# A change to a kernel

A Trainium2 kernel in raw Bass for eight cores. Each change is traced through the code before it is run; then its result is given, and at the end why.

## The inputs

From the reference program:

~~~python
kernel_name = 'mk_sandwich_d1_jaxref_1024_862c37'
def setup_inputs(seed: int = 0):
    np.random.seed(seed)
    _w = jnp.asarray
    def _L0_attn_setup():
        import jax, jax.numpy as jnp
        import numpy as np
        B, T = (4, 4096)
        D_MODEL, N_HEADS = (1024, 16)
        N_SINKS, WINDOW = (4, 512)
        D_HEAD = D_MODEL // N_HEADS
        key = jax.random.key(seed)
        k1, k2, k3, k4, k5 = jax.random.split(key, 5)
        s = D_MODEL ** (-0.5)
        x = jax.random.normal(k1, (B, T, D_MODEL), dtype=jnp.float32)
        Wq = jax.random.normal(k2, (D_MODEL, D_MODEL), dtype=jnp.float32) * s
        Wk = jax.random.normal(k3, (D_MODEL, D_MODEL), dtype=jnp.float32) * s
        Wv = jax.random.normal(k4, (D_MODEL, D_MODEL), dtype=jnp.float32) * s
        Wo = jax.random.normal(k5, (D_MODEL, D_MODEL), dtype=jnp.float32) * s
        return {'x': x, 'Wq': Wq, 'Wk': Wk, 'Wv': Wv, 'Wo': Wo}
    _L0_attn_in = _L0_attn_setup()
    def _L0_ffn_setup():
        import jax, jax.numpy as jnp
        import numpy as np
        def _bitlinear(x, w_latent):
            scale = jax.lax.stop_gradient(jnp.clip(jnp.mean(jnp.abs(w_latent), axis=1, keepdims=True), 1e-05, None))
            tern = jnp.clip(jnp.round(w_latent / scale), -1.0, 1.0)
            w = w_latent + jax.lax.stop_gradient(tern - w_latent)
            return x @ (w * scale).T
        key = jax.random.key(seed)
        ks = jax.random.split(key, 6)
        dim, hidden, rank = (1024, 4096, 16)
        B, S = (4, 4096)
        x = jax.random.normal(ks[0], (B, S, dim), dtype=jnp.float32)
        w_fc = 0.02 * jax.random.normal(ks[1], (hidden, dim), dtype=jnp.float32)
        w_proj = 0.02 * jax.random.normal(ks[2], (dim, hidden), dtype=jnp.float32)
        u = 0.02 * jax.random.normal(ks[3], (hidden, rank), dtype=jnp.float32)
        v = 0.02 * jax.random.normal(ks[4], (rank, dim), dtype=jnp.float32)
        fast_b = jax.random.normal(ks[5], (rank, rank), dtype=jnp.float32)
        gate = jnp.float32(0.05)
        return {'x': x, 'fast_b': fast_b, 'w_fc': w_fc, 'w_proj': w_proj, 'u': u, 'v': v, 'gate': gate}
    _L0_ffn_in = _L0_ffn_setup()
    _d = {
        "L0_attn_x": _L0_attn_in["x"],
        "L0_attn_Wq": _L0_attn_in["Wq"],
        "L0_attn_Wk": _L0_attn_in["Wk"],
        "L0_attn_Wv": _L0_attn_in["Wv"],
        "L0_attn_Wo": _L0_attn_in["Wo"],
        "L0_ffn_fast_b": _L0_ffn_in["fast_b"],
        "L0_ffn_w_fc": _L0_ffn_in["w_fc"],
        "L0_ffn_w_proj": _L0_ffn_in["w_proj"],
        "L0_ffn_u": _L0_ffn_in["u"],
        "L0_ffn_v": _L0_ffn_in["v"],
        "L0_ffn_gate": _L0_ffn_in["gate"],
    }
    _x0 = _d["L0_attn_x"]
    _d["L0_attn_x"] = jax.random.normal(jax.random.fold_in(jax.random.key(seed), 1), (2, 16384, 1024), dtype=_x0.dtype)
    del _x0
    return _d
~~~

## The kernel

This version passes the check below. Parts that the changes do not touch are left out, as marked.

~~~python
import numpy as np
from contextlib import ExitStack
import concourse.bass as bass
import concourse.mybir as mybir
from concourse.bass_utils import run_bass_kernel_spmd
F32 = mybir.dt.float32
BF16 = mybir.dt.bfloat16
FP8 = mybir.dt.float8e4
AF = mybir.ActivationFunctionType
ALU = mybir.AluOpType
AX = mybir.AxisListType
B, T, D = 2, 16384, 1024
HF, R = 4096, 16
NH, DH, SINKS, WIN, CTX = 16, 64, 4, 512, 516
# ... lines 15 to 19 left out
TOK = NIN + NACT
EPS = 1e-5
NEG = -1.0e9
TT = 512
NTILE = TOK // TT
NSUB = TT // 128
NI = TOK // 128
ROWB = TOK - 256
DCN = D // 128
HCN = HF // 128
# ... lines 30 to 63 left out
STEP_D = {4: 0, 7: 1, 9: 2, 11: 3}
# ... lines 65 to 74 stand in the diff
    t_mw = DI("mw", [128, CTX])
# ... lines 76 to 83 left out
    t_wpj = DI("wpj", [D, HF])
    t_u = DI("u", [128, NFU * R])
    t_v = DI("v", [R, D])
# ... lines 87 to 92 stand in the diff
        s_fc = sbuf("Sfc", [128, DCN * HF], BF16)
        s_pj = sbuf("Spj", [128, HCN * D], FP8)
        hsc2 = sbuf("hsc2", [128, NFU], F32)
        oscb = sbuf("oscb", [128, D], F32)
        cvec = sbuf("cvecs", [128, 8], F32)
        identb = sbuf("identb", [128, 128], BF16)
        identf = sbuf("identf", [128, 128], F32)
        r2 = sbuf("r2", [128, HCN * TT], BF16)
        xnT = sbuf("xnT", [128, DCN * TT], BF16)
# ... lines 102 to 109 stand in the diff
        lv2 = sbuf("lv2", [128, NI], F32)
        rs1 = sbuf("rs1", [128, NI], F32)
        rs2 = sbuf("rs2", [128, NI], F32)
# ... lines 113 to 135 left out
        with ExitStack() as actx:
# ... lines 137 to 139 left out
            QA = asb("QA", [128, 256], BF16)
            QB = asb("QB", [128, DCN * NH], BF16)
            KS = asb("KS", [128, DCN * SINKS], BF16)
            VS = asb("VS", [SINKS, D], BF16)
# ... lines 144 to 160 left out
            with ExitStack() as kctx:
                ksb = lambda n, s, dt: kctx.enter_context(
                    nc.sbuf_tensor(n, s, dt))
                KT = ksb("KT", [128, 2 * WIN], BF16)
# ... lines 165 to 169 left out
        fcb = [octx.enter_context(nc.psum_tensor(f"fcb{i}", [128, 512], F32))
               for i in range(3)]
        pjp = octx.enter_context(nc.psum_tensor("pjp", [128, 1024], F32))
        xp = octx.enter_context(nc.psum_tensor("xp", [128, 1024], F32))
        pt = octx.enter_context(nc.psum_tensor("pt", [128, 1024], BF16))
        pjb = [pjp[:, 0:512], pjp[:, 512:1024]]
# ... lines 176 to 192 left out
        yy = xy[2:4]
# ... lines 194 to 197 left out
        xA = ctxT[:, 2 * D:4 * D].bitcast(F32)
# ... lines 199 to 204 stand in the diff
            return xne[i - 6] if i in (6, 7) else xn[i % 2][:]
        def turn_bank(i):
            return (pt[:] if i < NSUB else
                    (pjb[0].bitcast(BF16), pjb[1].bitcast(BF16), pt[:],
                     xb[0])[i - NSUB])
        sem = lambda n: octx.enter_context(nc.semaphore(n))
# ... lines 211 to 219 left out
        d_xs = [sem("d_xs0"), sem("d_xs1")]
        d_xt = [sem("d_xt0"), sem("d_xt1")]
        d_xr = [sem("d_xr0"), sem("d_xr1")]
        d_out = [sem("d_out0"), sem("d_out1")]
# ... lines 224 to 246 left out
        a_osc = sem("a_osc")
# ... lines 248 to 272 left out
        p_fc = sem("p_fc")
        a_rl = sem("a_rl")
        v_r2 = sem("v_r2")
        a_r2 = sem("a_r2")
        p_pj = sem("p_pj")
        v_x1 = sem("v_x1")
        a_x1 = sem("a_x1")
        v_xn = sem("v_xn")
# ... lines 281 to 283 left out
        v_y = sem("v_y")
        v_st = sem("v_st")
        v_y2 = sem("v_y2")
        a_y2 = sem("a_y2")
# ... lines 288 to 293 stand in the diff
        @block.sync
        def _(sync):
# ... lines 296 to 308 left out
            def wload(n):
                if n < NFU:
                    src = t_wfc[n * 128:(n + 1) * 128, :]
                else:
                    q, k = divmod(n - NFU, 4)
                    src = t_wpj[q * 128:(q + 1) * 128, k * D:(k + 1) * D]
                sync.dma_start(stg[SLOT[n]][:], src).then_inc(
                    d_stg[SLOT[n]], 16)
            def load(dst, i, landed):
# ... lines 318 to 330 left out
            def turn(i):
                s = i % NSUB
                sync.dma_start_transpose(
                    xnT3[:, :, s * 128:s * 128 + 128], xn_of(i)
                ).then_inc(d_xt[i % 2], 16)
            def after_norm1(i):
                if i >= NI:
                    return
                sync.wait_ge(v_xn, i + 1)
                if i % NSUB == 0:
                    sync.wait_ge(p_fc, HCN * (i // NSUB))
                turn(i)
                if i + 2 < NI:
                    load(xs[i % 2], i + 2, d_xs[i % 2])
            def after_norm2(i):
                sync.wait_ge(v_out, i + 1)
                sync.dma_start(t_out[i * 128:(i + 1) * 128, :], yy[i % 2][:]
# ... lines 348 to 353 stand in the diff
                    h = 4 * q + STEP_D[s]
                    sync.wait_ge(v_pn, h + 1)
                    if h > 0:
                        sync.wait_ge(p_o, h)
                    else:
                        sync.wait_ge(v_pad, 1)
                    sync.dma_start_transpose(
                        PT[:].rearrange("p (c t) -> p c t", t=128), Pb[:]
                    ).then_inc(d_pt, 16)
# ... lines 363 to 378 left out
            for m in range(NUNIT):
# ... lines 380 to 389 left out
                if m == USERS[8][-1]:
                    load(xs[1], 9, d_xs[1])
                if m == USERS[1][-1]:
# ... lines 393 to 417 stand in the diff
                sync.dma_start(t_out[TOK - 128:TOK, cols], yy[1][:, cols]
                               ).then_inc(d_out[1], 16)
            sync.wait_ge(d_out[0], 16 * (NI // 2))
            sync.wait_ge(d_out[1], 16 * (NI // 2) + 16)
        @block.gpsimd
        def _(gp):
            def rows(g):
                if g > 1:
                    gp.wait_ge(v_lnr, g - 1)
                gp.dma_start(crow[g % 2][0:GROWS[g], :],
                             t_ctx[g * 128:g * 128 + GROWS[g], :]
                             ).then_inc(d_row[g % 2], 16)
# ... lines 430 to 435 stand in the diff
                inst.then_inc(g_own, 1)
                gp.wait_ge(g_own, own[0])
            def group(g):
                gp.wait_ge(a_abs, GRP * g + GRP)
# ... lines 440 to 458 left out
                else:
# ... lines 460 to 470 left out
                    gp.tensor_scalar(nthr[:, q:q + 1], thr[:, q:q + 1], -1.0,
                                     None, ALU.mult).then_inc(g_thr, 1)
            gp.dma_start(identb[:], t_id[:, :]).then_inc(d_cst, 16)
            gp.wait_ge(d_us, 16)
# ... lines 475 to 486 stand in the diff
            weights(1, piece(t_wq, 0))
            for q in range(4):
                gp.wait_ge(p_k, 2 * q + 2)
                weights(3 * q + 2, piece(t_wv, q))
                gp.wait_ge(p_q, q + 1)
# ... lines 492 to 508 left out
        def _(te):
            def turn(i):
                te.wait_ge(v_xn, i + 1)
                if 0 < i < NSUB:
                    te.wait_ge(a_xt, i)
                if i == NSUB:
                    te.wait_ge(v_lr, NFU)
                if i == 2:
                    te.wait_ge(a_ut, 1)
                for dc in range(DCN):
                    tr = te.transpose(turn_bank(i)[:, dc * 128:dc * 128 + 128],
                                      xn_of(i)[:, dc * 128:dc * 128 + 128],
                                      identb[:])
                tr.then_inc(p_xt, 1)
# ... lines 523 to 534 left out
            def fc(j, hc):
# ... lines 536 to 540 left out
                elif j == 1:
                    if hc > 2 and hc % 2 == 1:
                        te.wait_ge(a_rl, n - 2)
                    elif hc > 2:
                        te.wait_ge(v_r2, hc // 2 - 1)
                elif n - 3 >= 2 * HCN:
# ... lines 547 to 552 stand in the diff
                        bank,
                        s_fc[:, dci * HF + hc * 128:dci * HF + hc * 128 + 128],
                        xnT[:, dci * TT:(dci + 1) * TT],
                        start=(dci == 0), stop=(dci == DCN - 1))
                mm.then_inc(p_fc, 1)
            def proj_part(i, half, lo, hi, dst):
                j, s = divmod(i, NSUB)
                for hc in range(lo, hi):
                    if s == 0 and half == 0 and j == 0:
                        te.wait_ge(a_r2, hc + 1)
# ... lines 563 to 570 stand in the diff
                                   hc * TT + s * 128 + 128],
                        spj_even[:, hc // 2, hc % 2,
# ... lines 573 to 575 left out
            def proj(i, half):
                n = 2 * i + half
                if i < NSUB:
                    if i > 1:
                        te.wait_ge(v_y, n - 3)
                    else:
                        te.wait_ge(a_rl, 2 * HCN)
                        te.wait_ge(v_r2, HCN // 2)
                    proj_part(i, 1, 0, HCN, pjb[i % 2]).then_inc(p_pj, 2)
# ... lines 585 to 590 stand in the diff
                if g > 0:
# ... lines 592 to 817 left out
            for n in range(NUNIT):
# ... lines 819 to 837 left out
                if n >= NFU + 16:
# ... lines 839 to 841 left out
                    mm = proj_part(m // 4, 0, m % 4 * 8, m % 4 * 8 + 8,
# ... lines 843 to 848 left out
            for j in range(NTILE):
                i = NSUB * j
                if j > 1:
                    rows_in(j)
                    for hc in range(HCN):
# ... lines 854 to 867 stand in the diff
            def settled(inst):
                own[0] += 1
                inst.then_inc(a_own, 1)
                sc.wait_ge(a_own, own[0])
# ... lines 872 to 875 left out
            def rstd1(i):
                sc.wait_ge(v_x1, i + 1)
                rstd(rs1[:, i:i + 1], lv1[:, i:i + 1],
                     mv1[:, 2 * i + 1:2 * i + 2]).then_inc(a_x1, 1)
            def rstd2(i):
                sc.wait_ge(v_y2, i + 1)
                rstd(rs2[:, i:i + 1], lv2[:, i:i + 1],
                     mv2[:, 2 * i + 1:2 * i + 2]).then_inc(a_y2, 1)
            def turned(i):
                s = i % NSUB
                sc.wait_ge(p_xt, i + 1)
                sc.activation(xnT3[:, :, s * 128:s * 128 + 128],
                              turn_bank(i).rearrange("p (c t) -> p c t",
                                                     t=128),
                              AF.Copy).then_inc(a_xt, 1)
            def relu(j, hc):
                n = HCN * j + hc
                if 1 < n < HCN + 2:
                    sc.wait_ge(a_r2, n - 1)
                elif HCN < n < 2 * HCN + 2 and hc % 2 == 0:
# ... lines 896 to 901 stand in the diff
                    sc.wait_ge(g_thr, hc // GRP + 1)
                sc.wait_ge(p_fc, n + 1)
                bank = late[hc % 3] if j == 1 else fcb[n % 3][:, 0:TT]
                scale = thr if j == 0 or (j == 1 and hc % 2 == 0) else hsc2
                sc.activation(rpp[n % 2][:], bank, AF.Relu,
                              scale=scale[:, hc:hc + 1]).then_inc(a_rl, 1)
            def square(j, hc):
# ... lines 909 to 920 left out
                sc.wait_ge(a_rl, HCN * j + hc + 1)
                sc.activation(squares(j)[:, hc * TT:(hc + 1) * TT],
                              rpp[hc % 2][:], AF.Square).then_inc(a_r2, 1)
            def second(hc):
# ... lines 925 to 930 stand in the diff
                              pt[:].rearrange("p (c t) -> p c t", t=128),
                              AF.Copy).then_inc(a_ev, 1)
            def abssum(n):
# ... lines 934 to 936 left out
                sc.activation(absd[:], stg[SLOT[n]][:], AF.Abs,
                              accum_out=wsum[:, n:n + 1],
                              saturate=False).then_inc(a_abs, 1)
# ... lines 940 to 1113 left out
                    ut_copy(n // GRP + 1)
# ... lines 1115 to 1143 stand in the diff
            settled(sc.activation(nmean[:, 1:2], nmean[:, 0:1], AF.Copy,
                                  scale=rs2[:, NI - 1:NI]))
            sc.activation(yy[1][:, 512:1024], yy[1][:, 512:1024], AF.Identity,
                          scale=rs2[:, NI - 1:NI],
                          bias=nmean[:, 1:2]).then_inc(a_half, 1)
# ... lines 1149 to 1154 stand in the diff
                ve.wait_ge(v_own, own[0])
# ... lines 1156 to 1183 left out
            def norm1(i):
                stats1(i)
                apply1(i)
            def scaled(i, half):
                n = 2 * i + half
                cols = slice(512 * half, 512 * half + 512)
                if half == 0 and i > 1:
                    ve.wait_ge(d_out[i % 2], 16 * (i // 2))
                if i < NSUB and half == 0:
                    src = held[i]
                    ve.wait_ge(p_early, i + 1)
                else:
                    src = pjb[i % 2] if i < NSUB else pjb[half]
                    ve.wait_ge(p_pj, n + 1)
# ... lines 1198 to 1210 stand in the diff
                                         mv2[:, 2 * i:2 * i + 1],
                                         rs2[:, i:i + 1],
                                         ALU.subtract, ALU.mult))
            def plus_x(i):
                ve.wait_ge(d_xr[i % 2], 16 * (i // 2 + 1)
                           + (16 if i == NI - 2 else 0))
                ve.tensor_tensor(yy[i % 2][:], yy[i % 2][:], xr[i % 2][:],
                                 ALU.add).then_inc(v_out, 1)
# ... lines 1219 to 1225 left out
            def last_rows(i):
# ... lines 1227 to 1235 left out
                for half in range(2):
                    cols = slice(512 * half, 512 * half + 512)
# ... lines 1238 to 1242 left out
            def square(j, hc):
                n = HCN * j + hc
                ve.wait_ge(a_rl, n + 1)
                if j == 1 and hc in (1, 29):
                    m = NFU if hc == 1 else NUNIT
                    for k in range(m - 3, m):
                        if k in BY_PE:
                            ve.wait_ge(p_un, EVAC[k])
                        else:
                            ve.wait_ge(d_tr[k % 3], TURN_AT[k])
                bank = late[hc % 3] if j == 1 else fcb[n % 3][:, 0:TT]
                ve.tensor_tensor(squares(j)[:, hc * TT:(hc + 1) * TT], bank,
                                 rpp[n % 2][:], ALU.mult).then_inc(v_r2, 1)
            def cut(n):
# ... lines 1257 to 1280 left out
                ve.scalar_tensor_tensor(dst, stg[SLOT[n]][:],
# ... lines 1282 to 1287 stand in the diff
                settled(ve.bn_stats(ast6[0:n, 6:12], src[:, 512:1024]))
                ve.bn_aggr(amv[0:n, 2 * g:2 * g + 2],
# ... lines 1290 to 1350 left out
            def attend_end(t):
                q, s = divmod(t - T_QUAD, QSTEPS)
                if 0 <= t < NG:
                    ln_end(t)
                elif 0 <= q < 4 and s in STEP_S:
                    weights_of(4 * q + STEP_S[s])
                elif t == T_NORM:
                    residual_end(0, yA, xA)
                elif t == T_NORM + 1:
                    residual_end(1, yB[:], xB)
            def attend(t):
                if 0 <= t < NG:
                    ln(t)
                elif T_QUAD <= t < T_LAST:
                    q, s = divmod(t - T_QUAD, QSTEPS)
                    if s in STEP_S:
                        scores(4 * q + STEP_S[s])
                elif t == T_LAST:
                    row_scores()
                elif t == T_NORM:
                    residual(0, yA)
                elif t == T_NORM + 1:
                    residual(1, yB[:])
# ... lines 1374 to 1395 left out
                    apply1(STATS[n])
# ... lines 1397 to 1451 stand in the diff
    x = np.ascontiguousarray(np.asarray(L0_attn_x, dtype=np.float32))
# ... lines 1453 to 1475 left out
    for core in range(8):
# ... lines 1477 to 1490 left out
        cs = np.arange(SINKS)[None, :]
# ... lines 1492 to 1504 left out
    for core in range(8):
# ... lines 1506 to 1513 left out
~~~

## The check

Each version is built for the chip and then run in the instruction-level simulator with its race detector on. The run must end, and the outputs must be finite and agree with the reference within bounds. A version can fail by a data race, a semaphore race, a deadlock, NaN or inf, wrong values, a read of memory that it has not written, or a refusal by the build. The simulator fills memory that was never written with NaN and refuses most reads of bytes that still belong to an earlier tile. The race detector takes semaphore waits and drains, with what follows from them, as order. Queue order serves between TensorE's matmuls and transposes, except in the row-tile case below; on another engine it does not order a compute instruction's write after an earlier compute instruction's read, whatever the distance. It also counts as data races, when nothing orders them, two engines on one PSUM bank and 32-partition quadrant, reads included; two matmuls from different row tiles of one tiling mode into one bank and quadrant; and two Pool instructions in which different Q7 cores both read or both write the same 16 partitions, the cores being counted from each operand's start partition. A wait on an engine's compute instruction covers its earlier compute instructions. Most reads of SBUF or PSUM bytes last written under another tensor's name are refused, padding included.

## Change 1, to the kernel above

~~~diff
--- before.py
+++ after.py
@@ -65,10 +65,28 @@
 STEP_O = {7: 0, 9: 1, 11: 2, 12: 3}
 def fc_step(j, hc):
     return 16 * (j - 2) + hc // 4 - 1
-def proj_step(j, s, half):
-    return 16 * (j - 2) + 7 + 2 * s + half
+def proj_step(j, k):
+    return 16 * (j - 2) + 7 + k
+NPROD = 7
+SUM_AD, ONLY_A, SUM_AB, DIF_BD, ONLY_D, SUM_CD, DIF_CA = range(NPROD)
+COMBOS = [(ALU.add, (0, 0), (1, 1)),
+          (ALU.subtract, (0, 1), (1, 1)),
+          (None, (1, 1), None),
+          (ALU.add, (1, 0), (1, 1)),
+          (ALU.subtract, (1, 0), (0, 0)),
+          (None, (0, 0), None),
+          (ALU.add, (0, 0), (0, 1))]
+STAGED = [(0, 1), (1, 1), (0, 2), (2, 1), (3, 1), (4, 1), (4, 2)]
+NSTAGE = 5
+NRING = 3
+STEP_AFTER = {1: 0, 3: 1, 4: 2, 6: 3, 8: 4, 10: 5, 11: 6, 13: 7}
+def product(j, p):
+    return NPROD * (j - 2) + p
+def groups_to(j, p, pr):
+    return 2 * product(j, p) + pr + 1
 def build_nc():
-    nc = bass.Bass("TRN2", target_bir_lowering=False)
+    nc = bass.Bass("TRN2", target_bir_lowering=False,
+                   dynamic_dma_scratch_size=8192)
     DI = lambda n, s: nc.dram_tensor(n, s, F32, kind="ExternalInput")
     t_x = DI("x", [TOK, D])
     t_ctx = DI("ctx", [CN, D])
@@ -87,6 +105,7 @@
     t_fbT = DI("fbT", [R, R])
     t_gate = DI("gate", [R, 1])
     t_xa = nc.dram_tensor("xa", [NACT, D], F32, kind="Internal")
+    t_bc = nc.dram_tensor("bc", [NPROD * 128, HF * 2], FP8, kind="Internal")
     t_out = nc.dram_tensor("out", [TOK, D], F32, kind="ExternalOutput")
     with ExitStack() as octx:
         sbuf = lambda n, s, dt: octx.enter_context(nc.sbuf_tensor(n, s, dt))
@@ -102,8 +121,9 @@
         xs = [sbuf(f"xs{i}", [128, D], F32) for i in range(2)]
         xn = [sbuf(f"xn{i}", [128, D], BF16) for i in range(2)]
         rpp = [sbuf(f"rpp{i}", [128, TT], F32) for i in range(2)]
+        c21 = [sbuf(f"c21{i}", [128, 512], F32) for i in range(2)]
         st6 = sbuf("st6", [128, 12], F32)
-        s2 = sbuf("s2", [128, 12], F32)
+        s2 = sbuf("s2", [128, 24], F32)
         mv1 = sbuf("mv1", [128, 2 * NI], F32)
         mv2 = sbuf("mv2", [128, 2 * NI], F32)
         lv1 = sbuf("lv1", [128, NI], F32)
@@ -199,6 +219,24 @@
         xB = wsl[0][0:1, :].bitcast(F32)
         spj_pair = s_pj[:].bitcast(BF16).rearrange("p (c o) -> p c o", o=D)
         spj_even = s_pj[:].rearrange("p (c o e) -> p c e o", o=D, e=2)
+        quarter = lambda ap: ap.rearrange("p (c o) -> p c o", o=512)
+        ring = [quarter(s_pj[:, k * 2 * HF:(k + 1) * 2 * HF])
+                for k in range(NRING)]
+        xsl = s_pj[:, NRING * 2 * HF:].bitcast(BF16).rearrange(
+            "p (c t) -> p c t", t=256)
+        stage = [quarter(xnT[:].bitcast(FP8))] + [
+            quarter(r2[:, k * HF:(k + 1) * HF].bitcast(FP8))
+            for k in range(4)]
+        r4 = r2[:].rearrange("p (c e t) -> p c e t", e=2, t=TT)
+        qa, qb = r4[:, :, 0, 0:256], r4[:, :, 1, 0:256]
+        qc, qd = r4[:, :, 0, 256:512], r4[:, :, 1, 256:512]
+        pair = lambda pr: slice(pr * 128, pr * 128 + 128)
+        low, high = slice(0, 512), slice(512, 1024)
+        t22 = rpp
+        sixth = pt[:].bitcast(F32)
+        pbank = [pjb[0], pjb[1], sixth, fcb[0][:], fcb[1][:], fcb[2][:],
+                 pjb[0], pjb[1], fcb[0][:], fcb[1][:], fcb[2][:], sixth,
+                 pjb[0], pjb[1]]
         def squares(j):
             return r2b if j == 1 else r2
         def xn_of(i):
@@ -288,6 +326,25 @@
         v_out = sem("v_out")
         v_nm = sem("v_nm")
         a_half = sem("a_half")
+        v_bc = sem("v_bc")
+        a_bc = sem("a_bc")
+        d_st = [sem(f"d_st{i}") for i in range(NSTAGE)]
+        d_ring = [sem(f"d_ring{i}") for i in range(NRING)]
+        v_xs = sem("v_xs")
+        v_xab = sem("v_xab")
+        v_bd = sem("v_bd")
+        v_xcd = sem("v_xcd")
+        v_ca = sem("v_ca")
+        p_pr = sem("p_pr")
+        a_m1 = sem("a_m1")
+        a_m3 = sem("a_m3")
+        a_m4 = sem("a_m4")
+        v_t11 = sem("v_t11")
+        v_t22 = sem("v_t22")
+        v_c12 = sem("v_c12")
+        v_c22 = sem("v_c22")
+        v_c21 = sem("v_c21")
+        v_y21 = sem("v_y21")
         v_own = sem("v_own")
         a_own = sem("a_own")
         block = octx.enter_context(nc.Block())
@@ -348,6 +405,19 @@
                                ).then_inc(d_out[i % 2], 16)
                 if i + 2 < NI:
                     load(xr[i % 2], i + 2, d_xr[i % 2])
+            def combined(j, p):
+                m = product(j, p)
+                if m >= NPROD * (NTILE - 2):
+                    return
+                if m < NPROD:
+                    sync.wait_ge(d_st[STAGED[m][0]], 16 * STAGED[m][1])
+                if m >= NRING:
+                    sync.wait_ge(p_pr, 2 * (m - NRING) + 2)
+                p = m % NPROD
+                sync.dma_start(s_pj[:, (m % NRING) * 2 * HF:
+                                    (m % NRING + 1) * 2 * HF],
+                               t_bc[p * 128:(p + 1) * 128, :]
+                               ).then_inc(d_ring[m % NRING], 16)
             def attend(t):
                 q, s = divmod(t - T_QUAD, QSTEPS)
                 if 0 <= q < 4 and s in STEP_D:
@@ -393,25 +463,45 @@
                     load(xr[1], 1, d_xr[1])
                 if m == USERS[0][-1]:
                     load(xr[0], 0, d_xr[0])
-            for j in range(NTILE):
+            for i in range(NSUB):
+                if i < 2:
+                    sync.wait_ge(v_xn, 2 * NSUB + i + 1)
+                    load(xs[i], 10 + i, d_xs[i])
+                after_norm2(i)
+            sync.wait_ge(p_fc, 2 * HCN)
+            sync.wait_ge(d_st[0], 32)
+            turn(8)
+            turn(9)
+            for s in range(NSUB):
+                if s < 3:
+                    after_norm2(NSUB + s)
+                if s < 2:
+                    after_norm1(10 + s)
+            for j in range(2, NTILE):
                 i = NSUB * j
-                if j > 1:
-                    attend(fc_step(j, 3))
-                if j > 0:
+                attend(fc_step(j, 3))
+                if j == 2:
                     after_norm2(i - 1)
-                if j > 1:
-                    for hc in range(7, HCN, 4):
-                        attend(fc_step(j, hc))
-                for s in range(NSUB):
-                    if j > 0 and s < 3:
-                        after_norm1(i + 4 + s)
-                        if s == 2:
-                            after_norm1(i + 7)
-                    if j > 1:
-                        attend(proj_step(j, s, 0))
-                        attend(proj_step(j, s, 1))
-                    if s < 3:
-                        after_norm2(i + s)
+                    sync.wait_ge(p_pj, 4 * NSUB)
+                    sync.wait_ge(v_bc, 5)
+                    sync.wait_ge(a_bc, 2)
+                    for p in range(NRING):
+                        combined(2, p)
+                else:
+                    after_norm2(i - 2)
+                    after_norm2(i - 1)
+                for hc in range(7, HCN, 4):
+                    attend(fc_step(j, hc))
+                for g in range(2 * NPROD):
+                    if g in (0, 1, 3, 6):
+                        after_norm1(i + 4 + (0, 1, 3, 6).index(g))
+                    if g % 2 == 1:
+                        combined(j, g // 2 + NRING)
+                    if g in STEP_AFTER:
+                        attend(proj_step(j, STEP_AFTER[g]))
+                    if g in (9, 10):
+                        after_norm2(i + g - 9)
+            after_norm2(NI - 2)
             for half in range(2):
                 cols = slice(512 * half, 512 * half + 512)
                 sync.wait_ge(v_out, NI + half)
@@ -430,6 +520,11 @@
             def weights(m, src):
                 gp.dma_start(wsl[m % 2][:], src).then_inc(d_wt[m % 2], 16)
             piece = lambda t, q: t[q * 128:(q + 1) * 128, :]
+            def combined(p):
+                k = STAGED[p][0]
+                src = (xnT[:] if k == 0 else r2[:, (k - 1) * HF:k * HF])
+                gp.dma_start(t_bc[p * 128:(p + 1) * 128, :],
+                             src.bitcast(FP8)).then_inc(d_st[k], 16)
             own = [0]
             def settled(inst):
                 own[0] += 1
@@ -475,12 +570,26 @@
             gp.wait_ge(d_cv, 16)
             for g in range((NFU + NPU) // GRP):
                 group(g)
+            gp.wait_ge(v_bc, 1)
+            combined(SUM_AD)
+            gp.wait_ge(a_bc, 1)
+            combined(SUM_AB)
+            gp.wait_ge(v_bc, 2)
+            combined(ONLY_A)
+            gp.wait_ge(a_bc, 2)
+            combined(SUM_CD)
+            gp.wait_ge(v_bc, 3)
+            combined(DIF_BD)
+            gp.wait_ge(v_bc, 4)
+            combined(ONLY_D)
             gp.wait_ge(p_pj, 4 * NSUB)
             rows(0)
             rows(1)
             gp.dma_start(mask[:], t_mw[:, :]).then_inc(d_msk, 16)
             gp.dma_start(msB[:], t_ms[:, :]).then_inc(d_msk, 16)
             weights(0, piece(t_wk, 0))
+            gp.wait_ge(v_bc, 5)
+            combined(DIF_CA)
             for g in range(2, NG):
                 rows(g)
             gp.wait_ge(v_lnr, NG)
@@ -547,6 +656,11 @@
                     te.wait_ge(v_r2, n - 2 - 3 * HCN // 2)
                 if j == 2 and hc < 3:
                     te.wait_ge((v_y, a_osc, v_y)[hc], (7, 2, 5)[hc])
+                elif j > 2 and hc < 3 and n % 3 < 2:
+                    te.wait_ge(a_m4, 2 * (j - 3) + n % 3 + 1)
+                    te.wait_ge(v_t11, 6 * (j - 3) + n % 3 + 5)
+                elif j > 2 and hc < 3:
+                    te.wait_ge(v_c21, 2 * (j - 3) + 1)
                 bank = late[hc % 3] if j == 1 else fcb[n % 3][:, 0:TT]
                 for dci in range(DCN):
                     mm = te.matmul(
@@ -563,8 +677,6 @@
                     elif s == 0 and half == 0 and j == 1:
                         te.wait_ge(a_r2, HCN + HCN // 2)
                         te.wait_ge(v_r2, HCN // 2)
-                    elif s == 0 and half == 0:
-                        te.wait_ge(v_r2, HCN * (j - 2) + HCN // 2 + hc + 1)
                     mm = te.matmul(
                         dst,
                         squares(j)[:, hc * TT + s * 128:
@@ -585,6 +697,42 @@
                     return
                 te.wait_ge(v_y, n - 1)
                 proj_part(i, half, 0, HCN, pjb[half]).then_inc(p_pj, 1)
+            def prod(j, p, pr):
+                m = product(j, p)
+                lhs = (xsl, qa, xsl, qb, qd, xsl, qc)[p]
+                if pr == 0:
+                    te.wait_ge(d_ring[m % NRING], 16 * (m // NRING + 1))
+                if p == SUM_AD:
+                    if j == 2:
+                        te.wait_ge(v_y, 4 * NSUB)
+                    else:
+                        te.wait_ge(v_c22, 2 * (j - 3) + pr + 1)
+                elif p == ONLY_A:
+                    if pr == 0 and j > 2:
+                        te.wait_ge(v_c21, 2 * (j - 3) + 2)
+                elif p == SUM_AB:
+                    te.wait_ge(v_xab, 2 * (j - 2) + pr + 1)
+                elif p == DIF_BD:
+                    te.wait_ge(v_bd, 2 * (j - 2) + pr + 1)
+                    te.wait_ge(a_m1, 2 * (j - 2) + pr + 1)
+                elif p == ONLY_D and pr == 0:
+                    te.wait_ge(a_m3, 2 * (j - 2) + 2)
+                    te.wait_ge(v_t22, 4 * (j - 2) + 2)
+                elif p == ONLY_D:
+                    te.wait_ge(v_t11, 6 * (j - 2) + 1)
+                elif p == SUM_CD:
+                    te.wait_ge(v_xcd, 2 * (j - 2) + pr + 1)
+                    te.wait_ge(v_t11, 6 * (j - 2) + 2)
+                else:
+                    te.wait_ge(v_ca, 2 * (j - 2) + pr + 1)
+                    te.wait_ge(v_t11, 6 * (j - 2) + pr + 3)
+                for c in range(HCN // 2):
+                    if p == SUM_AD and pr == 0 and c % 2 == 0:
+                        te.wait_ge(v_xs, 8 * (j - 2) + c // 2 + 1)
+                    mm = te.matmul(pbank[2 * p + pr], lhs[:, c, pair(pr)],
+                                   ring[m % NRING][:, c, :],
+                                   start=(c == 0), stop=(c == HCN // 2 - 1))
+                mm.then_inc(p_pr, 1)
             def ut(g):
                 te.wait_ge(g_us, g + 1)
                 te.wait_ge(a_xt, NSUB if g > 0 else 2)
@@ -854,14 +1002,14 @@
                         fc(j, hc)
                         if hc % 4 == 3:
                             attend(fc_step(j, hc))
-                for s in range(NSUB):
+                    for g in range(2 * NPROD):
+                        prod(j, *divmod(g, 2))
+                        if g in STEP_AFTER:
+                            attend(proj_step(j, STEP_AFTER[g]))
+                for s in range(NSUB if j < 2 else 0):
                     if j > 0:
                         proj(i + s, 0)
-                    if j > 1:
-                        attend(proj_step(j, s, 0))
                     proj(i + s, 1)
-                    if j > 1:
-                        attend(proj_step(j, s, 1))
         @block.scalar
         def _(sc):
             own = [0]
@@ -896,6 +1044,8 @@
                     sc.wait_ge(a_r2, n - hc // 2 if j == 1 else 3 * HCN // 2)
                 elif j == 1 and n > HCN:
                     sc.wait_ge(v_r2, hc // 2)
+                elif j > 2 and hc < 2:
+                    sc.wait_ge(v_c22, 2 * (j - 3) + hc + 1)
                 elif n > 2 * HCN:
                     sc.wait_ge(v_r2, n - 1 - 3 * HCN // 2)
                 if j == 0 and hc % GRP == 0:
@@ -925,6 +1075,39 @@
                 relu(1, hc)
                 if hc % 2 == 0:
                     square(1, hc)
+            def combine(p, blk):
+                _, (e, h), _ = COMBOS[p]
+                k, turns = STAGED[p]
+                if turns == 2:
+                    sc.wait_ge(d_st[k], 16)
+                if k > 0:
+                    sc.wait_ge(p_pj, 2 * NSUB)
+                cs = slice(4 * blk, 4 * blk + 4)
+                cp = sc.activation(stage[k][:, cs, :],
+                                   spj_even[:, cs, e,
+                                            h * 512:h * 512 + 512], AF.Copy,
+                                   saturate=False)
+                if blk == 3:
+                    cp.then_inc(a_bc, 1)
+            def first_part(j, pr):
+                i = NSUB * j + pr
+                if pr == 0:
+                    sc.wait_ge(v_r2, HCN * (j - 2) + HCN // 2 + HCN)
+                sc.wait_ge(d_out[i % 2], 16 * (i // 2))
+                sc.wait_ge(p_pr, groups_to(j, SUM_AD, pr))
+                sc.activation(yy[pr][:, low], pbank[pr], AF.Copy)
+                sc.activation(t22[pr][:], pbank[pr], AF.Copy
+                              ).then_inc(a_m1, 1)
+            def copy_12(j, pr):
+                sc.wait_ge(p_pr, groups_to(j, ONLY_A, pr))
+                sc.activation(yy[pr][:, high], pbank[2 * ONLY_A + pr],
+                              AF.Copy).then_inc(a_m3, 1)
+            def copy_21(j, pr):
+                if j > 2:
+                    sc.wait_ge(v_y21, 2 * (j - 3) + pr + 1)
+                sc.wait_ge(p_pr, groups_to(j, ONLY_D, pr))
+                sc.activation(c21[pr][:], pbank[2 * ONLY_D + pr],
+                              AF.Copy).then_inc(a_m4, 1)
             def evac(n):
                 sc.wait_ge(p_un, EVAC[n])
                 sc.activation(sfc3[:, :, n * 128:n * 128 + 128],
@@ -1115,29 +1298,51 @@
             out_scale(1)
             for hc in LATE:
                 second(hc)
-            for j in range(NTILE):
+            rstd1(8)
+            rstd2(0)
+            rstd1(9)
+            rstd2(1)
+            rstd2(2)
+            combine(SUM_AB, 0)
+            combine(SUM_AB, 1)
+            rstd2(3)
+            combine(SUM_AB, 2)
+            combine(SUM_AB, 3)
+            rstd2(4)
+            combine(SUM_CD, 0)
+            combine(SUM_CD, 1)
+            rstd1(10)
+            rstd2(5)
+            combine(SUM_CD, 2)
+            combine(SUM_CD, 3)
+            rstd1(11)
+            rstd2(6)
+            for j in range(2, NTILE):
                 i = NSUB * j
-                more = 0 < j < NTILE - 1
-                if j == 1:
-                    rstd2(i - 1)
-                if j > 1:
-                    for hc in range(HCN):
-                        relu(j, hc)
-                        if hc == 3:
-                            rstd2(i - 1)
-                        if hc % 4 == 3:
-                            attend(fc_step(j, hc))
-                for s in range(NSUB):
-                    if more and s < 3:
-                        rstd1(i + 4 + s)
-                        if s == 2:
-                            rstd1(i + 7)
-                    if j > 1:
-                        attend(proj_step(j, s, 0))
-                    if s < 3:
-                        rstd2(i + s)
-                    if j > 1:
-                        attend(proj_step(j, s, 1))
+                more = j < NTILE - 1
+                for hc in range(HCN):
+                    relu(j, hc)
+                    if hc == 3:
+                        rstd2(i - 1)
+                    if hc % 4 == 3:
+                        attend(fc_step(j, hc))
+                if more:
+                    rstd1(i + 4)
+                for g in range(2 * NPROD):
+                    if g < 2:
+                        first_part(j, g)
+                    elif g // 2 == ONLY_A:
+                        copy_12(j, g % 2)
+                    elif g // 2 == ONLY_D:
+                        copy_21(j, g % 2)
+                    if g in STEP_AFTER:
+                        attend(proj_step(j, STEP_AFTER[g]))
+                    if more and g in (1, 3, 6):
+                        rstd1(i + 5 + (1, 3, 6).index(g))
+                    if g in (8, 9):
+                        rstd2(i + g - 8)
+                    if g == 12:
+                        rstd2(i + 2)
             rstd2(NI - 1)
             sc.wait_ge(a_y2, NI)
             sc.wait_ge(v_nm, 1)
@@ -1149,6 +1354,7 @@
         @block.vector
         def _(ve):
             own = [0]
+            stats_made = [0]
             def settled(inst):
                 own[0] += 1
                 inst.then_inc(v_own, 1)
@@ -1198,13 +1404,20 @@
                 ve.tensor_tensor(yy[i % 2][:, cols], src, oscb[:, cols],
                                  ALU.mult).then_inc(v_y, 1)
                 ve.wait_ge(v_y, n + 1)
-                if half == 0 and i > 0:
-                    ve.wait_ge(v_y2, i)
-                ve.bn_stats(s2[:, 6 * half:6 * half + 6],
-                            yy[i % 2][:, cols]).then_inc(v_st, 1)
+                stat(i, half)
+            def stat(i, half):
+                if i > 1:
+                    ve.wait_ge(v_y2, i - 1)
+                at = 12 * (i % 2) + 6 * half
+                stats_made[0] += 1
+                ve.bn_stats(s2[:, at:at + 6],
+                            yy[i % 2][:, 512 * half:512 * half + 512]
+                            ).then_inc(v_st, 1)
             def stats2(i):
-                ve.wait_ge(v_st, 2 * i + 2)
-                ve.bn_aggr(mv2[:, 2 * i:2 * i + 2], s2[:]).then_inc(v_y2, 1)
+                ve.wait_ge(v_st, stats_made[0])
+                ve.bn_aggr(mv2[:, 2 * i:2 * i + 2],
+                           s2[:, 12 * (i % 2):12 * (i % 2) + 12]
+                           ).then_inc(v_y2, 1)
             def norm2(i):
                 ve.wait_ge(a_y2, i + 1)
                 settled(ve.tensor_scalar(yy[i % 2][:], yy[i % 2][:],
@@ -1282,6 +1495,111 @@
                                         thr[:, c:c + 1], below[n % 2][:],
                                         ALU.is_gt, ALU.subtract,
                                         saturate=sat).then_inc(v_ab, 1)
+            def combine(p, blk):
+                op, (e0, h0), (e1, h1) = COMBOS[p]
+                k, turns = STAGED[p]
+                if p == SUM_AD:
+                    ve.wait_ge(p_fc, 2 * HCN)
+                else:
+                    ve.wait_ge(p_pj, 2 * NSUB)
+                if turns == 2:
+                    ve.wait_ge(d_st[k], 16)
+                cs = slice(4 * blk, 4 * blk + 4)
+                made = ve.tensor_tensor(
+                    stage[k][:, cs, :],
+                    spj_even[:, cs, e0, h0 * 512:h0 * 512 + 512],
+                    spj_even[:, cs, e1, h1 * 512:h1 * 512 + 512], op,
+                    saturate=False)
+                if blk == (2 if p == DIF_CA else 3):
+                    made.then_inc(v_bc, 1)
+            def sum_ad(j, blk):
+                if j == 2 and blk == 0:
+                    ve.wait_ge(a_bc, 2)
+                    ve.wait_ge(p_pj, 4 * NSUB)
+                c = slice(2 * blk, 2 * blk + 2)
+                ve.wait_ge(v_r2, HCN * (j - 2) + HCN // 2 + 4 * blk + 4)
+                ve.tensor_tensor(xsl[:, c, :], qa[:, c, :], qd[:, c, :],
+                                 ALU.add).then_inc(v_xs, 1)
+            def sum_ab(j, pr):
+                t = pair(pr)
+                ve.wait_ge(p_pr, groups_to(j, SUM_AD, pr))
+                ve.tensor_tensor(xsl[:, :, t], qa[:, :, t], qb[:, :, t],
+                                 ALU.add).then_inc(v_xab, 1)
+            def dif_bd(j, pr):
+                t = pair(pr)
+                ve.tensor_tensor(qb[:, :, t], qb[:, :, t], qd[:, :, t],
+                                 ALU.subtract).then_inc(v_bd, 1)
+            def sum_cd(j, pr):
+                t = pair(pr)
+                ve.wait_ge(p_pr, groups_to(j, SUM_AB, pr))
+                ve.tensor_tensor(xsl[:, :, t], qc[:, :, t], qd[:, :, t],
+                                 ALU.add).then_inc(v_xcd, 1)
+            def dif_ca(j, pr):
+                t = pair(pr)
+                ve.tensor_tensor(qc[:, :, t], qc[:, :, t], qa[:, :, t],
+                                 ALU.subtract).then_inc(v_ca, 1)
+            def add_12(j, pr):
+                ve.wait_ge(a_m3, 2 * (j - 2) + pr + 1)
+                ve.wait_ge(p_pr, groups_to(j, SUM_AB, pr))
+                ve.tensor_tensor(yy[pr][:, high], yy[pr][:, high],
+                                 pbank[2 * SUM_AB + pr], ALU.add
+                                 ).then_inc(v_c12, 1)
+            def add_11(j, pr, p):
+                k = (SUM_AB, DIF_BD, ONLY_D).index(p)
+                if k == 0:
+                    ve.wait_ge(a_m1, 2 * (j - 2) + pr + 1)
+                else:
+                    ve.wait_ge(v_t11, 6 * (j - 2) + 2 * k + pr - 1)
+                ve.wait_ge(p_pr, groups_to(j, p, pr))
+                ve.tensor_tensor(yy[pr][:, low], yy[pr][:, low],
+                                 pbank[2 * p + pr],
+                                 ALU.subtract if k == 0 else ALU.add
+                                 ).then_inc(v_t11, 1)
+            def add_22(j, pr, p):
+                k = (ONLY_A, SUM_CD).index(p)
+                if k == 0:
+                    ve.wait_ge(a_m1, 2 * (j - 2) + pr + 1)
+                else:
+                    ve.wait_ge(v_t22, 4 * (j - 2) + pr + 1)
+                ve.wait_ge(p_pr, groups_to(j, p, pr))
+                ve.tensor_tensor(t22[pr][:], t22[pr][:], pbank[2 * p + pr],
+                                 ALU.add if k == 0 else ALU.subtract
+                                 ).then_inc(v_t22, 1)
+            def add_21(j, pr):
+                ve.wait_ge(a_m4, 2 * (j - 2) + pr + 1)
+                ve.tensor_tensor(c21[pr][:], c21[pr][:],
+                                 pbank[2 * SUM_CD + pr], ALU.add
+                                 ).then_inc(v_c21, 1)
+            def y12(j, pr):
+                ve.wait_ge(v_c12, 2 * (j - 2) + pr + 1)
+                settled(ve.tensor_tensor(yy[pr][:, high], yy[pr][:, high],
+                                         oscb[:, high], ALU.mult))
+                stat(NSUB * j + pr, 1)
+            def y11(j, pr):
+                ve.wait_ge(v_t11, 6 * (j - 2) + pr + 5)
+                settled(ve.tensor_tensor(yy[pr][:, low], yy[pr][:, low],
+                                         oscb[:, low], ALU.mult))
+                stat(NSUB * j + pr, 0)
+            def y22(j, pr):
+                i = NSUB * j + 2 + pr
+                ve.wait_ge(d_out[i % 2], 16 * (i // 2))
+                ve.wait_ge(v_t22, 4 * (j - 2) + pr + 3)
+                ve.wait_ge(p_pr, groups_to(j, DIF_CA, pr))
+                ve.tensor_tensor(yy[pr][:, high], t22[pr][:],
+                                 pbank[2 * DIF_CA + pr], ALU.add
+                                 ).then_inc(v_c22, 1)
+                ve.wait_ge(v_c22, 2 * (j - 2) + pr + 1)
+                settled(ve.tensor_tensor(yy[pr][:, high], yy[pr][:, high],
+                                         oscb[:, high], ALU.mult))
+                stat(i, 1)
+            def y21(j, pr):
+                i = NSUB * j + 2 + pr
+                ve.wait_ge(d_out[i % 2], 16 * (i // 2))
+                ve.wait_ge(v_c21, 2 * (j - 2) + pr + 1)
+                ve.tensor_tensor(yy[pr][:, low], c21[pr][:], oscb[:, low],
+                                 ALU.mult).then_inc(v_y21, 1)
+                ve.wait_ge(v_y21, 2 * (j - 2) + pr + 1)
+                stat(i, 0)
             def stats(g, src):
                 n = src.shape[0]
                 ve.bn_stats(ast6[0:n, 0:6], src[:, 0:512])
@@ -1397,55 +1715,116 @@
             for hc in LATE:
                 if hc % 2 == 1:
                     square(1, hc)
-            for j in range(NTILE):
+            ve.wait_ge(a_osc, 2)
+            for i in range(NSUB):
+                scaled(i, 0)
+                if i < 2:
+                    norm1(8 + i)
+                scaled(i, 1)
+                stats2(i)
+                if i < 2:
+                    combine(SUM_AD, 2 * i)
+                    combine(SUM_AD, 2 * i + 1)
+                norm2(i)
+                plus_x(i)
+            made = [(p, b) for p in (ONLY_A, DIF_BD, ONLY_D) for b in range(4)]
+            made.append((DIF_CA, 3))
+            for i in range(NSUB, 2 * NSUB):
+                scaled(i, 0)
+                for p, b in made[:2]:
+                    combine(p, b)
+                made = made[2:]
+                if i in (5, 6):
+                    norm1(5 + i)
+                if i < 2 * NSUB - 1:
+                    scaled(i, 1)
+                    stats2(i)
+                    for p, b in made[:2]:
+                        combine(p, b)
+                    made = made[2:]
+                    norm2(i)
+                    plus_x(i)
+            for j in range(2, NTILE):
                 i = NSUB * j
-                more = 0 < j < NTILE - 1
-                if j == 1:
-                    scaled(i - 1, 1)
-                    stats2(i - 1)
-                    norm2(i - 1)
-                    plus_x(i - 1)
-                if j > 1:
-                    for hc in range(HCN):
-                        square(j, hc)
-                        if hc % 4 == 0 and hc > 0:
-                            attend_end(fc_step(j, hc - 1))
-                        if hc == 1:
-                            scaled(i - 1, 1)
-                        elif hc == 2:
-                            stats2(i - 1)
-                        elif hc == 4:
-                            norm2(i - 1)
-                        elif hc == 5:
-                            plus_x(i - 1)
-                        if hc % 4 == 3:
-                            attend(fc_step(j, hc))
-                for s in range(NSUB):
-                    if j == 0 and s == 0:
-                        ve.wait_ge(a_osc, 2)
-                        scaled(0, 0)
-                    if more and s < 3:
-                        norm1(i + 4 + s)
-                        if s == 2:
-                            norm1(i + 7)
-                    if j > 0 or s > 0:
-                        scaled(i + s, 0)
-                    if j > 1 and s == 0:
-                        attend_end(fc_step(j, HCN - 1))
-                    if j > 1:
-                        attend(proj_step(j, s, 0))
-                        attend_end(proj_step(j, s, 0))
-                    if s < 3:
-                        scaled(i + s, 1)
-                        stats2(i + s)
-                    if j > 1:
-                        attend(proj_step(j, s, 1))
-                        attend_end(proj_step(j, s, 1))
-                    if s < 3:
-                        norm2(i + s)
-                        plus_x(i + s)
-            scaled(NI - 1, 1)
+                more = j < NTILE - 1
+                if j > 2:
+                    y22(j - 1, 1)
+                    y21(j - 1, 1)
+                for hc in range(HCN):
+                    if j == 2 and hc % 8 == 0:
+                        k, turns = 1 + hc // 8, 2 if hc == 24 else 1
+                        ve.wait_ge(d_st[k], 16 * turns)
+                    square(j, hc)
+                    if hc % 4 == 0 and hc > 0:
+                        attend_end(fc_step(j, hc - 1))
+                    if hc == 0 and j > 2:
+                        attend(proj_step(j - 1, 7))
+                        stats2(i - 1)
+                    elif hc == 0:
+                        scaled(i - 1, 1)
+                        stats2(i - 1)
+                    elif hc == 1 and j > 2:
+                        attend_end(proj_step(j - 1, 7))
+                        norm2(i - 2)
+                    elif hc == 2 and j > 2:
+                        plus_x(i - 2)
+                    elif hc == 4:
+                        norm2(i - 1)
+                    elif hc == 5:
+                        plus_x(i - 1)
+                    if j == 2 and hc in (1, 2, 3):
+                        combine(DIF_CA, hc - 1)
+                    if hc % 4 == 3:
+                        sum_ad(j, hc // 4)
+                        attend(fc_step(j, hc))
+                if more:
+                    norm1(i + 4)
+                attend_end(fc_step(j, HCN - 1))
+                for g in range(2 * NPROD):
+                    p, pr = divmod(g, 2)
+                    if p == SUM_AD:
+                        sum_ab(j, pr)
+                    elif p == ONLY_A:
+                        add_22(j, pr, p)
+                        if pr == 1:
+                            dif_bd(j, 0)
+                            dif_bd(j, 1)
+                    elif p == SUM_AB:
+                        add_12(j, pr)
+                        add_11(j, pr, p)
+                        sum_cd(j, pr)
+                    elif p == DIF_BD:
+                        add_11(j, pr, p)
+                        dif_ca(j, pr)
+                        y12(j, pr)
+                    elif p == ONLY_D:
+                        add_11(j, pr, p)
+                        y11(j, pr)
+                        stats2(i + pr)
+                        if pr == 1:
+                            norm2(i)
+                            plus_x(i)
+                    elif p == SUM_CD:
+                        add_22(j, pr, p)
+                        add_21(j, pr)
+                        if pr == 0:
+                            norm2(i + 1)
+                            plus_x(i + 1)
+                    elif pr == 0:
+                        y22(j, 0)
+                        y21(j, 0)
+                        stats2(i + 2)
+                    if g in STEP_AFTER and g < 13:
+                        attend(proj_step(j, STEP_AFTER[g]))
+                    if more and g in (1, 3, 6):
+                        norm1(i + 5 + (1, 3, 6).index(g))
+                    if g in STEP_AFTER and g < 13:
+                        attend_end(proj_step(j, STEP_AFTER[g]))
+            y22(NTILE - 1, 1)
+            y21(NTILE - 1, 1)
             stats2(NI - 1)
+            norm2(NI - 2)
+            plus_x(NI - 2)
             last_rows(NI - 1)
     return nc
 def _stage_inputs(L0_attn_x, Wq, Wk, Wv, Wo, fast_b, w_fc, w_proj, u, v, gate):
~~~

### Trace

1. Hunks, in order.
- Constants: seven products, a ring of three weight slots, five staging areas, `STEP_AFTER`; scratch set to 8192.
- New DRAM tensor `t_bc`; new SBUF `c21`; `s2` doubled to 24 columns.
- Views: `ring`, `xsl` over `s_pj`; `stage` over `xnT` and `r2`; `qa`..`qd` over `r2`; `sixth` over `pt`; `pbank`.
- New semaphores.
- SP: `combined` loads and reordered stores and loads. Pool: stores of staged weights to `t_bc`.
- TensorE: new `fc` waits, `prod`. ScalarE: `combine`, `first_part`, `copy_12`, `copy_21`. VectorE: `combine`, sums and differences, output adds, `stat`, new tile loop.

2. Is the algebra right? A = [[qa,qb],[qc,qd]] and B[e][h]. M1=(a+d)(B11+B22), M3=a(B12-B22), M5=(a+b)B22, M7=(b-d)(B21+B22), M4=d(B21-B11), M2=(c+d)B11, M6=(c-a)(B11+B12). `COMBOS` matches each. C11=M1-M5+M7+M4 is `add_11`; C12=M3+M5; C21=M4+M2; C22=M1+M3-M2+M6. This is Strassen. Ternary sums lie in -2..2 and are exact in FP8.

3. Do the views fit? `s_pj` has 32768 bytes per partition: the rings take 3×8192 = 24576, and `xsl` takes 8192 = 16×256 bf16. `xnT` is 4096 bf16 = 8192 FP8. `r2` is 16384 bf16 = four areas of 8192 FP8. `c21` adds 4096 bytes and `s2` 48, while the requested scratch is 8192. The Trainium skill gives 16 KiB for that carveout, so space is not tightened if that was the earlier size. All views stay within one tensor's name.

4. Staging. `SUM_AD` writes `xnT` after `p_fc` 64. `SUM_AB` rewrites it after `d_st[0]` 16. `turn(8)` waits `d_st[0]` 32. The `r2` areas wait `p_pj` 8, when the j=0 projections are done. For j=2, `square` waits `d_st[1 + hc//8]`, 32 for the last area. DIF_CA block 3 is built at i=7 (13 entries: 4+4+4+1), blocks 0..2 at hc 1..3, and `v_bc` reaches 5 on block 2.

5. Can `sum_ad(2,0)` overwrite bytes a combine still reads? `xsl` is c 12..15. The last reader on VectorE of those c is `combine(DIF_CA, 3)`, before `square(2,0)`. `sum_ad` waits `v_r2` for `square(2,3)`, which covers it. `combine(DIF_CA, 2)` reads only c 8..11. ScalarE readers are covered by `a_bc` 2 and TensorE readers by `p_pj` 16.

6. Ring. `combined(2,p)` waits `p_pj` 16, `v_bc` 5, `a_bc` 2 and its `d_st`. Slot reuse waits `p_pr` 2(m-3)+2, both groups of the earlier user. `d_ring` counts 16 per use.

7. Banks. `pjb` is reused at DIF_BD after `a_m1`, at DIF_CA after `v_t11` +3+pr (`add_11` of DIF_BD), and at the next SUM_AD after `v_c22`. `fcb0` at ONLY_D waits `v_t22` +2; `fcb1` waits `v_t11` +1, and VectorE's earlier `add_12` on that bank is covered; `fcb2` waits +2. `sixth` at SUM_CD group 1 follows the `a_m3` and `v_t22` waits taken at ONLY_D. The next tile's `fc` waits `a_m4`, `v_t11` +5 or `v_c21`. These close.

8. In-place differences. `dif_bd` writes `qb[:, :, t]`, which `sum_ab(j, pr)` read earlier on VectorE. What orders the write after that read? VectorE issues `sum_ab(j,0)`, `sum_ab(j,1)`, then `add_22(j,0)`, `add_22(j,1)`, `dif_bd(j,0)`, `dif_bd(j,1)`. `dif_bd` itself has no wait. `add_22` waits `a_m1` and `p_pr` up to `groups_to(j, ONLY_A, pr)`. `a_m1` follows from SUM_AD's `p_pr`. TensorE waits on `v_xab` only at SUM_AB, after ONLY_A, so that `p_pr` count does not imply that `sum_ab` finished.

9. In tiles with `more`, `norm1(i + 5)` stands at g=1, after `sum_ab(j,1)`. Its body is left out in part, but a wait on its own results would cover the earlier reads. In the last tile `more` is false, so no `norm1` runs. The attention step there, `attend(proj_step(j, 0))`, would have to act; its constants are left out, though attention feeds rows that `norm1` has consumed in the preceding tile, so it should be idle. Nothing printed then orders `sum_ab`'s read of `qb` before `dif_bd`'s write.

10. The same question for `dif_ca`. `sum_cd(j,0)` reads `qc` at g=4 and `dif_ca(j,0)` writes it at g=6. Between them:
- g=5: `add_12(j,1)` waits `a_m3` and `p_pr` of SUM_AB group 1, which needs `v_xab` only. `add_11(j,1)` waits `a_m1`. `sum_cd(j,1)` waits `p_pr`.
- g=6: `add_11(j,0,DIF_BD)` waits `v_t11` 6(j-2)+1, which is `add_11(j,0,SUM_AB)`, issued before `sum_cd(j,0)`. It also waits DIF_BD's `p_pr`, whose TensorE waits are `d_ring`, `v_bd` and `a_m1`, none of them behind `sum_cd`.

`v_xcd` is awaited by TensorE only at SUM_CD, g=10. For tile 2, only `attend(proj_step(2, 2))` and `attend_end(proj_step(2, 2))` at g=4 stand between and could wait; for the last tile they should be idle. For pr=1 the `settled` multiply in `y12(j,0)` falls between and closes it.

11. Does VectorE's queue close this anyway? The Trainium skill describes a pipeline flush after each VectorE op, but warns that it is not a visibility fence, and the stated check says queue order outside TensorE does not order a write after an earlier read at any distance. So the pairs in steps 8 and 10 likely count as races.

12. A second doubt: step 7 of `STEP_AFTER`. ScalarE and TensorE run `attend(proj_step(j,7))` before the next tile's `relu` and `fc`. VectorE runs it after `square(j+1,0)`, which waits `a_rl`. If ScalarE's step waits on VectorE's `scores`, that is a cycle whenever t = 16(j-2)+14 is a score step. `STEP_S`, `T_QUAD` and `QSTEPS` are left out, so this stays possible only.

13. Other own-engine orders. `stat` writes alternate halves of `s2` after `v_y2` i-1. `stats2` waits `stats_made`, a running count; with j>2 the order of `stat(i,1)` and `stat(i,0)` does not matter. `sum_ab` over `xsl` waits SUM_AD's `p_pr`, and `sum_cd` waits SUM_AB's. `y21` into `yy` low waits `d_out`. These close.

14. Ranking: the unordered write after read on `qc` at `dif_ca(j,0)`, and on `qb` at `dif_bd` in the last tile, rests on printed lines for the final tile on every schedule. The `qc` pair may already appear in tile 2, before the step-7 cycle could bite. The cycle depends on unseen tables. The forecast is a data race on `r2`.

Verdict before the run: it fails with a data race (chance of passing: 15 in 100).

### Result

The version failed with a data race.

~~~text
PsumBankConflict: PSUM bank conflict (core 0): DVE READ(pt) and the earlier Activation READ(pt) both use PSUM bank 7, partitions 0-31, and nothing orders them: the earlier instruction is Activation instruction #315 and engine DVE is only synchronized with Activation instructions through #314.
Prior Instruction I-7242 : ACT Activation out=[dt.float32@xy2_set+512:[[1024, 128], [1, 512]]] in=[dt.float32@pt_set:[[512, 128], [1, 512]], 0, 1, 0] func=ActivationFunctionType.Copy  update:S[a_m3]++1
Current Instruction I-8987 : DVE TensorTensor out=[dt.float32@rpp0_set:[[512, 128], [1, 512]]] in=[dt.float32@rpp0_set:[[512, 128], [1, 512]], dt.float32@pt_set:[[512, 128], [1, 512]]] op=AluOpType.add  update:S[v_t22]++1
~~~

## Trying a fix

VectorE's `add_22(j, 0, ONLY_A)` reads `pt` (bank 7, `rpp0`, `v_t22`), while ScalarE's `copy_12(j, 0)`, instruction #315 with `a_m3`, reads it too. Both await only the product's `p_pr`. The change's `add_22` waits `a_m1`, which `first_part` raises before `copy_12`; hence VectorE knows ScalarE through #314. Reads of one bank by two engines need an order. A wait of `add_22` on `a_m3` supplies it and covers `a_m1`; VectorE is chosen because its `add_12` needs that copy anyway. The same slip stands at ONLY_D: `copy_21` and `add_11` both read `fcb[0]`, then `fcb[1]`, so `add_11` must await `a_m4`. The separate write-after-read gaps of trace steps 8 and 10 get waits on `v_xab` and `v_xcd`.

~~~diff
--- before.py
+++ after.py
@@ -1528,4 +1528,5 @@
             def dif_bd(j, pr):
                 t = pair(pr)
+                ve.wait_ge(v_xab, 2 * (j - 2) + pr + 1)
                 ve.tensor_tensor(qb[:, :, t], qb[:, :, t], qd[:, :, t],
                                  ALU.subtract).then_inc(v_bd, 1)
@@ -1537,4 +1538,5 @@
             def dif_ca(j, pr):
                 t = pair(pr)
+                ve.wait_ge(v_xcd, 2 * (j - 2) + pr + 1)
                 ve.tensor_tensor(qc[:, :, t], qc[:, :, t], qa[:, :, t],
                                  ALU.subtract).then_inc(v_ca, 1)
@@ -1551,4 +1553,6 @@
                 else:
                     ve.wait_ge(v_t11, 6 * (j - 2) + 2 * k + pr - 1)
+                if p == ONLY_D:
+                    ve.wait_ge(a_m4, 2 * (j - 2) + pr + 1)
                 ve.wait_ge(p_pr, groups_to(j, p, pr))
                 ve.tensor_tensor(yy[pr][:, low], yy[pr][:, low],
@@ -1559,5 +1563,5 @@
                 k = (ONLY_A, SUM_CD).index(p)
                 if k == 0:
-                    ve.wait_ge(a_m1, 2 * (j - 2) + pr + 1)
+                    ve.wait_ge(a_m3, 2 * (j - 2) + pr + 1)
                 else:
                     ve.wait_ge(v_t22, 4 * (j - 2) + pr + 1)
~~~

Each shared bank is now read by ScalarE first and VectorE second, and both in-place differences follow their readers. The new waits look free of a cycle: `copy_12` and `copy_21` need only products and VectorE results issued before the waiting adds; `rstd2(i)` between the copies needs `stats2(i)`, issued at group 8. What remains is the attention step 7 placement of trace step 12 and other left-out accesses to `pt` or `rpp`, which the first fault may have hidden. Chance of passing: 66 in 100.

The patched version deadlocked.

~~~text
DeadlockException: Deadlock detected!
simulate(): machine quiescent with 5 timeline(s) still parked — deadlock:
  Core 0: DVE waits for ACT, ACT waits for DVE.
  Core 0: DVE is stuck at I-9448 (EventSemaphore, just before kernel.py:1467): a_rl (Sem183) is 128 and must be >= 129. ACT I-7474 (Activation, kernel.py:1056) would add 1, but comes 5 instructions after I-7469, where ACT is stuck; 127 more instructions would add to it.
  Core 0: ACT is stuck at I-7469 (EventSemaphore, just before kernel.py:1181): v_mx (Sem170) is 7 and must be >= 8. DVE I-9455 (TensorScalarPtr, kernel.py:1636) would add 1, but comes 7 instructions after I-9448, where DVE is stuck; 9 more instructions would add to it.
[cut]
~~~

### A second try, on top of the first

The first patch held: no bank conflict shows, and a fault that it hid, the cycle of trace step 12, now does. `a_rl` 129 is `HCN * 4 + 0 + 1`, so VectorE stands in `square(4, 0)`. The `relu(4, 0)` that raises it follows ScalarE's `attend(proj_step(3, 7))`, issued after group 13 and likely the holder of the wait for `v_mx` 8. VectorE would raise `v_mx` 7 instructions later, in the attention step that the change put after that square. The message is cut, but this pair closes the circle. VectorE has to run the step before `square(j, 0)`, as ScalarE and TensorE run it before the tile. Moving VectorE's call alone leaves their order intact; `attend_end` may stay after `square(j, 1)`, as at the `fc` steps it follows the next square.

~~~diff
--- before.py
+++ after.py
@@ -1755,4 +1755,5 @@
                     y22(j - 1, 1)
                     y21(j - 1, 1)
+                    attend(proj_step(j - 1, 7))
                 for hc in range(HCN):
                     if j == 2 and hc % 8 == 0:
@@ -1763,5 +1764,4 @@
                         attend_end(fc_step(j, hc - 1))
                     if hc == 0 and j > 2:
-                        attend(proj_step(j - 1, 7))
                         stats2(i - 1)
                     elif hc == 0:
~~~

VectorE reaches the scores of step 30 without needing any `relu` of tile 4, so ScalarE gets `v_mx` 8 and then raises `a_rl` 129. The rows finished before them wait only on products, stores and VectorE sums of tile 3. No count or space changes, and the same move serves every later tile. The risk lies in left-out attention lines and in the tiles not yet simulated, where another race or a numerical miss may still show. Chance of passing: 70 in 100.

The patched version passed the check.

With the mended bank reads and the moved step the run passes; it was not run on a chip. Only the pair on `pt` at `ONLY_A` was reported; the `a_m4` wait at `ONLY_D` rests on the printed lines. The patch cures both faults and gives up overlapping reads. The `v_xab` and `v_xcd` waits, untested alone, may add unneeded order. False: "Both await only the product's `p_pr`" (`add_22` awaited `a_m1` too); "hence": `a_m1` 1 covers only `first_part(j, 0)`, so #314 follows from another wait. Placing `v_mx` guessed at left-out lines.

## Why change 1 failed

The rule, from the stated check: two engines on one bank and quadrant conflict even when both read, unless something orders them. Before the change, VectorE's `scaled` alone consumed a projection's bank, and `square` read an `fc` bank after `relu`, by `a_rl`.

The second fault's rule: no engine may wait, ahead of a step, for work that another engine issues only after it has that step's result. Before the change, VectorE ran the last projection step of a tile before the next tile's `square`, as ScalarE ran it before the next `relu`.

A chip is at risk from the first fault: the Trainium skill's page "PSUM — Partial Sum Buffer" reports ScalarE reads against VectorE reads on one bank and quadrant raising `PSUM_COLLISION`, with mostly wrong data for the colliding readers.

The trace in hindsight. The forecast was right, but by a wrong cause: steps 8 to 10 blame `qb` and `qc` in `r2`, while the conflict is two reads of `pt`.

Step 7, "These close", is false: it checks only TensorE's reuse of banks. `sixth` and `fcb0` at `ONLY_A`, and `fcb0` and `fcb1` at `ONLY_D`, are each read by ScalarE and VectorE without order.

Step 14, "rests on printed lines", is false: steps 9 and 10 assume left-out attention "should be idle". No run reported the pairs that step 11 says "count as races"; the patched version waits on `v_xab` and `v_xcd` there, so the runs do not show whether those pairs needed it.

Step 12 held: the cycle that it called "possible only" stopped the second run, and moving `attend(proj_step(j - 1, 7))` before `square(j, 0)` removed it.

To carry over. When a change lets two engines consume the same PSUM product, list every reader of each bank and check that some wait orders readers on different engines after one another, and not only after the matmul. When it moves a step that several engines share, check that no engine now waits, ahead of it, for work that another engine issues only after it has the step's result.
